# Pool-side pacing of the row gathers in the second and GAT layers, with a scratch tile for it

A Trainium2 kernel in raw Bass, reviewed for correctness before it was run.

## The reference

~~~python
import numpy as np
import jax
import jax.numpy as jnp
def _softmax(x, axis=-1):
    return jax.nn.softmax(x, axis=axis)
def _gelu(x):
    return jax.nn.gelu(x, approximate=True)
def _silu(x):
    return jax.nn.silu(x)
def _sigmoid(x):
    return jax.nn.sigmoid(x)
def _layernorm(x, axis=-1, eps=1e-05):
    m = jnp.mean(x, axis=axis, keepdims=True)
    v = jnp.var(x, axis=axis, keepdims=True)
    return (x - m) / jnp.sqrt(v + eps)
def _scatter_add(tgt, idx, src, axis=0):
    return tgt.at[idx].add(src)
def _segment_sum(src, seg, n):
    return jax.ops.segment_sum(src, seg, n)
kernel_name = 'mk_gnn_preln_d2_gnn_r8_703ef8'
def setup_inputs(seed: int=0):
    np.random.seed(seed)
    _w = jnp.asarray
    def _rec_inputs():
        import jax
        import jax.numpy as jnp
        _gk = jax.random.key(seed)
        x = -0.000124 + 1 * jax.random.normal(jax.random.fold_in(_gk, 1), (6250, 256), jnp.float32)
        _s = jax.random.randint(jax.random.fold_in(_gk, 2), (50000,), 0, 6250, jnp.int32)
        _d = jax.random.randint(jax.random.fold_in(_gk, 3), (50000,), 0, 6250, jnp.int32)
        _loop = jnp.arange(6250, dtype=jnp.int32)
        src = jnp.concatenate([_s, _d, _loop])
        dst = jnp.concatenate([_d, _s, _loop])
        _o = jnp.argsort(dst, stable=True)
        src = src[_o]
        dst = dst[_o]
        edge_weight = jax.random.uniform(jax.random.fold_in(_gk, 12), (106250,), jnp.float32, 0.0, 0.999999)
        return (x, src, dst, edge_weight)
    x, src, dst, edge_weight = _rec_inputs()
    def _L0_gnn_setup():
        import jax, jax.numpy as jnp
        import numpy as np
        N_NODES = 18870
        N_EDGES = 150000
        DIM = 256
        EPS = 1e-05
        def _layer_norm(x, g, b):
            mu = jnp.mean(x, axis=-1, keepdims=True)
            var = jnp.mean(jnp.square(x - mu), axis=-1, keepdims=True)
            return (x - mu) * jax.lax.rsqrt(var + EPS) * g + b
        def _gcn_conv(x, edge_index, edge_weight, W, b):
            n = x.shape[0]
            row, col = (edge_index[0], edge_index[1])
            loop = jnp.arange(n, dtype=row.dtype)
            row = jnp.concatenate([row, loop])
            col = jnp.concatenate([col, loop])
            ew = jnp.concatenate([edge_weight, jnp.ones((n,), dtype=x.dtype)])
            deg = jax.ops.segment_sum(ew, col, num_segments=n)
            dis = jnp.where(deg > 0, jax.lax.rsqrt(jnp.where(deg > 0, deg, 1.0)), 0.0)
            norm = dis[row] * ew * dis[col]
            h = x @ W.T
            msg = h[row] * norm[:, None]
            out = jax.ops.segment_sum(msg, col, num_segments=n)
            return out + b
        def _block(x, edge_index, edge_weight, g, bln, W, b):
            h = _layer_norm(x, g, bln)
            h = _gcn_conv(h, edge_index, edge_weight, W, b)
            h = jax.nn.relu(h)
            return x + h
        key = jax.random.key(seed)
        ks = jax.random.split(key, 8)
        s = 0.05
        return {'x': jax.random.normal(ks[0], (N_NODES, DIM), dtype=jnp.float32), 'edge_index': jax.random.randint(ks[1], (2, N_EDGES), 0, N_NODES, dtype=jnp.int64) if jax.config.jax_enable_x64 else jax.random.randint(ks[1], (2, N_EDGES), 0, N_NODES).astype(jnp.int32), 'edge_weight': jax.random.uniform(ks[2], (N_EDGES,), dtype=jnp.float32), 'ln6_g': jnp.ones((DIM,), jnp.float32), 'ln6_b': jnp.zeros((DIM,), jnp.float32), 'W6': jax.random.normal(ks[3], (DIM, DIM), jnp.float32) * s, 'b6': jnp.zeros((DIM,), jnp.float32), 'ln7_g': jnp.ones((DIM,), jnp.float32), 'ln7_b': jnp.zeros((DIM,), jnp.float32), 'W7': jax.random.normal(ks[4], (DIM, DIM), jnp.float32) * s, 'b7': jnp.zeros((DIM,), jnp.float32), 'Wp': jax.random.normal(ks[5], (DIM, DIM), jnp.float32) * s, 'bp': jnp.zeros((DIM,), jnp.float32)}
    _L0_gnn_all = _L0_gnn_setup()
    _L0_gnn_in = {k: v for k, v in _L0_gnn_all.items() if k in ('ln6_g', 'ln6_b', 'W6', 'b6', 'ln7_g', 'ln7_b', 'W7', 'b7', 'Wp', 'bp')}
    del _L0_gnn_all
    def _L1_gnn_setup():
        import jax, jax.numpy as jnp
        import numpy as np
        N = 1250
        E = 40000
        IN = 256
        H = 4
        C1 = 64
        C2 = 256
        def _segment_softmax(logits, seg, n):
            m = jax.lax.stop_gradient(jax.ops.segment_max(logits, seg, num_segments=n))
            e = jnp.exp(logits - m[seg])
            s = jax.ops.segment_sum(e, seg, num_segments=n)
            return e / (s[seg] + 1e-16)
        def _prelu(x, a):
            return jnp.where(x > 0, x, a * x)
        key = jax.random.key(seed)
        ks = jax.random.split(key, 12)
        g = lambda k, shp: jax.random.normal(k, shp, jnp.float32) * 0.05
        return {'x': jax.random.normal(ks[0], (N, IN), jnp.float32), 'edge_index': jax.random.randint(ks[1], (2, E), 0, N), 'gat_W': g(ks[2], (IN, H * C1)), 'att_src': g(ks[3], (H, C1)), 'att_dst': g(ks[4], (H, C1)), 'gat_bias': jnp.zeros((H * C1,), jnp.float32), 'prelu1_a': jnp.full((H * C1,), 0.25, jnp.float32), 'Wq': g(ks[5], (H * C1, C2)), 'bq': jnp.zeros((C2,), jnp.float32), 'Wk': g(ks[6], (H * C1, C2)), 'bk': jnp.zeros((C2,), jnp.float32), 'Wv': g(ks[7], (H * C1, C2)), 'bv': jnp.zeros((C2,), jnp.float32), 'Wskip': g(ks[8], (H * C1, C2)), 'bskip': jnp.zeros((C2,), jnp.float32), 'prelu2_a': jnp.full((C2,), 0.25, jnp.float32)}
    _L1_gnn_all = _L1_gnn_setup()
    _L1_gnn_in = {k: v for k, v in _L1_gnn_all.items() if k in ('gat_W', 'att_src', 'att_dst', 'gat_bias', 'prelu1_a', 'Wq', 'bq', 'Wk', 'bk', 'Wv', 'bv', 'Wskip', 'bskip', 'prelu2_a')}
    del _L1_gnn_all
    return {'x': x, 'src': src, 'dst': dst, 'edge_weight': edge_weight, 'L0_gnn_ln6_g': _L0_gnn_in['ln6_g'], 'L0_gnn_ln6_b': _L0_gnn_in['ln6_b'], 'L0_gnn_W6': _L0_gnn_in['W6'], 'L0_gnn_b6': _L0_gnn_in['b6'], 'L0_gnn_ln7_g': _L0_gnn_in['ln7_g'], 'L0_gnn_ln7_b': _L0_gnn_in['ln7_b'], 'L0_gnn_W7': _L0_gnn_in['W7'], 'L0_gnn_b7': _L0_gnn_in['b7'], 'L0_gnn_Wp': _L0_gnn_in['Wp'], 'L0_gnn_bp': _L0_gnn_in['bp'], 'L1_gnn_gat_W': _L1_gnn_in['gat_W'], 'L1_gnn_att_src': _L1_gnn_in['att_src'], 'L1_gnn_att_dst': _L1_gnn_in['att_dst'], 'L1_gnn_gat_bias': _L1_gnn_in['gat_bias'], 'L1_gnn_prelu1_a': _L1_gnn_in['prelu1_a'], 'L1_gnn_Wq': _L1_gnn_in['Wq'], 'L1_gnn_bq': _L1_gnn_in['bq'], 'L1_gnn_Wk': _L1_gnn_in['Wk'], 'L1_gnn_bk': _L1_gnn_in['bk'], 'L1_gnn_Wv': _L1_gnn_in['Wv'], 'L1_gnn_bv': _L1_gnn_in['bv'], 'L1_gnn_Wskip': _L1_gnn_in['Wskip'], 'L1_gnn_bskip': _L1_gnn_in['bskip'], 'L1_gnn_prelu2_a': _L1_gnn_in['prelu2_a']}
def reference(x, src, dst, edge_weight, L0_gnn_ln6_g, L0_gnn_ln6_b, L0_gnn_W6, L0_gnn_b6, L0_gnn_ln7_g, L0_gnn_ln7_b, L0_gnn_W7, L0_gnn_b7, L0_gnn_Wp, L0_gnn_bp, L1_gnn_gat_W, L1_gnn_att_src, L1_gnn_att_dst, L1_gnn_gat_bias, L1_gnn_prelu1_a, L1_gnn_Wq, L1_gnn_bq, L1_gnn_Wk, L1_gnn_bk, L1_gnn_Wv, L1_gnn_bv, L1_gnn_Wskip, L1_gnn_bskip, L1_gnn_prelu2_a):
    import jax
    import jax.numpy as jnp
    def _L0_gnn_ref(x, edge_index, edge_weight, ln6_g, ln6_b, W6, b6, ln7_g, ln7_b, W7, b7, Wp, bp):
        import jax, jax.numpy as jnp
        import numpy as np
        N_NODES = 18870
        N_EDGES = 150000
        DIM = 256
        EPS = 1e-05
        def _layer_norm(x, g, b):
            mu = jnp.mean(x, axis=-1, keepdims=True)
            var = jnp.mean(jnp.square(x - mu), axis=-1, keepdims=True)
            return (x - mu) * jax.lax.rsqrt(var + EPS) * g + b
        def _gcn_conv(x, edge_index, edge_weight, W, b):
            n = x.shape[0]
            row, col = (edge_index[0], edge_index[1])
            loop = jnp.arange(n, dtype=row.dtype)
            row = jnp.concatenate([row, loop])
            col = jnp.concatenate([col, loop])
            ew = jnp.concatenate([edge_weight, jnp.ones((n,), dtype=x.dtype)])
            deg = jax.ops.segment_sum(ew, col, num_segments=n)
            dis = jnp.where(deg > 0, jax.lax.rsqrt(jnp.where(deg > 0, deg, 1.0)), 0.0)
            norm = dis[row] * ew * dis[col]
            h = x @ W.T
            msg = h[row] * norm[:, None]
            out = jax.ops.segment_sum(msg, col, num_segments=n)
            return out + b
        def _block(x, edge_index, edge_weight, g, bln, W, b):
            h = _layer_norm(x, g, bln)
            h = _gcn_conv(h, edge_index, edge_weight, W, b)
            h = jax.nn.relu(h)
            return x + h
        x = _block(x, edge_index, edge_weight, ln6_g, ln6_b, W6, b6)
        x = _block(x, edge_index, edge_weight, ln7_g, ln7_b, W7, b7)
        return x @ Wp.T + bp
    def _L1_gnn_ref(x, edge_index, gat_W, att_src, att_dst, gat_bias, prelu1_a, Wq, bq, Wk, bk, Wv, bv, Wskip, bskip, prelu2_a):
        import jax, jax.numpy as jnp
        import numpy as np
        N = 1250
        E = 40000
        IN = 256
        H = 4
        C1 = 64
        C2 = 256
        def _segment_softmax(logits, seg, n):
            m = jax.lax.stop_gradient(jax.ops.segment_max(logits, seg, num_segments=n))
            e = jnp.exp(logits - m[seg])
            s = jax.ops.segment_sum(e, seg, num_segments=n)
            return e / (s[seg] + 1e-16)
        def _prelu(x, a):
            return jnp.where(x > 0, x, a * x)
        n = x.shape[0]
        loops = jnp.arange(n)
        src = jnp.concatenate([edge_index[0], loops])
        dst = jnp.concatenate([edge_index[1], loops])
        h = (x @ gat_W).reshape(n, H, C1)
        a_src = jnp.einsum('nhc,hc->nh', h, att_src)
        a_dst = jnp.einsum('nhc,hc->nh', h, att_dst)
        logits = jax.nn.leaky_relu(a_src[src] + a_dst[dst], negative_slope=0.2)
        alpha = _segment_softmax(logits, dst, n)
        msg = h[src] * alpha[:, :, None]
        x1 = jax.ops.segment_sum(msg, dst, num_segments=n).reshape(n, H * C1) + gat_bias
        x1 = _prelu(x1, prelu1_a)
        q = x1 @ Wq + bq
        k = x1 @ Wk + bk
        v = x1 @ Wv + bv
        s2, d2 = (edge_index[0], edge_index[1])
        scale = 1.0 / jnp.sqrt(jnp.float32(C2))
        logits2 = jnp.einsum('ec,ec->e', q[d2], k[s2]) * scale
        alpha2 = _segment_softmax(logits2, d2, n)
        out = jax.ops.segment_sum(v[s2] * alpha2[:, None], d2, num_segments=n)
        out = out + x1 @ Wskip + bskip
        return _prelu(out, prelu2_a)
    edge_index = jnp.stack([src, dst])
    h = jnp.maximum(_layernorm(x, axis=-1), 0.0)
    x = x + _L0_gnn_ref(h, edge_index, edge_weight, L0_gnn_ln6_g, L0_gnn_ln6_b, L0_gnn_W6, L0_gnn_b6, L0_gnn_ln7_g, L0_gnn_ln7_b, L0_gnn_W7, L0_gnn_b7, L0_gnn_Wp, L0_gnn_bp)
    h = jnp.maximum(_layernorm(x, axis=-1), 0.0)
    x = x + _L1_gnn_ref(h, edge_index, L1_gnn_gat_W, L1_gnn_att_src, L1_gnn_att_dst, L1_gnn_gat_bias, L1_gnn_prelu1_a, L1_gnn_Wq, L1_gnn_bq, L1_gnn_Wk, L1_gnn_bk, L1_gnn_Wv, L1_gnn_bv, L1_gnn_Wskip, L1_gnn_bskip, L1_gnn_prelu2_a)
    return x
_drawn_inputs = setup_inputs
def setup_inputs(seed=0):
    import zlib
    import numpy as np
    out = dict(_drawn_inputs(seed))
    spreads = {'L0_gnn_ln6_g': (1.0, 0.6),
     'L0_gnn_ln6_b': (0.0, 0.1),
     'L0_gnn_b6': (0.0, 0.1),
     'L0_gnn_ln7_g': (1.0, 0.6),
     'L0_gnn_ln7_b': (0.0, 0.1),
     'L0_gnn_b7': (0.0, 0.1),
     'L0_gnn_bp': (0.0, 0.1),
     'L1_gnn_gat_bias': (0.0, 0.1),
     'L1_gnn_prelu1_a': (0.25, 0.6),
     'L1_gnn_bq': (0.0, 2.0),
     'L1_gnn_bk': (0.0, 2.0),
     'L1_gnn_bv': (0.0, 0.1),
     'L1_gnn_bskip': (0.0, 0.1),
     'L1_gnn_prelu2_a': (0.25, 0.6)}
    factors = {'L1_gnn_att_src': 8.0, 'L1_gnn_att_dst': 29.269, 'L1_gnn_Wq': 21.854, 'L1_gnn_Wk': 8.0}
    for name, (base, spread) in spreads.items():
        noise = np.random.default_rng([zlib.crc32(name.encode()), seed]).standard_normal(out[name].shape)
        drawn = base * np.exp(spread * noise) if base else spread * noise
        out[name] = jnp.asarray(drawn.astype(out[name].dtype))
    for name, factor in factors.items():
        out[name] = (out[name] * factor).astype(out[name].dtype)
    return out
~~~

## The kernel before

This version passed the check below.

Parts that the change does not touch are left out, as marked.

~~~python
from contextlib import ExitStack
import concourse.bass as bass
from concourse import mybir
F32 = mybir.dt.float32
I32 = mybir.dt.int32
I16 = mybir.dt.int16
ALU = mybir.AluOpType
ACT = mybir.ActivationFunctionType
P = 128
N = 6250
E = 106250
D = 256
H = 4
HC = D // H
U = 8
GE = U * P
NG = -(-E // GE)
NC = NG * U
NT = -(-N // P)
NP = NT * P
NW = NP + P
ROW = 260
RW = D + 1
AGW = 264
AW = D + 3
SLOTS = P + 32
UW = 16
GW = UW * P
NGW = NC // UW
NBW = 4
QW = 4
NLOOP = 8
LN_EPS = 1e-5
BIG = 1.0e30
IOA = bass.IndirectOffsetOnAxis
TW = 6
NCH = -(-NC // P)
TABLE_BITS = (1 << 14) - 1
TABLE_FITS = "the table is worked out from the group's own destinations"
WINDOW_FITS = "a group's windows end less than P nodes after the next group's first node"
# ... lines 41 to 56 left out
def semaphores(nc, c, tag):
# ... lines 58 to 61 left out
    def sem(name):
        sems.append(nc.alloc_semaphore(tag + name))
# ... lines 64 to 75 left out
def first_layer(nc, m, a):
    TB = 4
    NTB = NGW // TB
    B = 16
    A = SLOTS // B
    LB = 7
    NLB = NT // LB
    CW = D + 1
    LD, ST, KN = 16, 32, 10
    NH = NBW * UW
    UB = UW // 4
    SD, QC, DC = D, D + 1, D + 2
    assert NTB * TB == NGW and NLB * LB == NT
    with ExitStack() as c:
        tag = "g1_"
        sb = lambda n, s, d=F32: c.enter_context(nc.sbuf_tensor(tag + n, s, d))
        sem = semaphores(nc, c, tag)
        psb = lambda n: c.enter_context(nc.psum_tensor(tag + n, [P, 512], F32))
        G = sb("G", [P, NBW, UW, AW])
# ... lines 95 to 126 left out
        with ExitStack() as rows_only:
            h = rows_only.enter_context(nc.sbuf_tensor(tag + "h", [P, NT, AW], F32))
# ... lines 129 to 131 left out
        psW = c.enter_context(nc.psum_tensor(tag + "psW", [P, 4, 512], F32))
# ... lines 133 to 151 left out
        WLOADS = ((m.w7, "W7T"), (m.wp, "WpT"), (m.wv, "Wv"), (m.wsk, "Wskip"))
        NWL = len(WLOADS) + len(m.ROWS) + 1
        turned_of = lambda b: (oh[:].rearrange("p u e -> p (u e)"), m.mk[:, 0:UW * P])[b % 2]
        @block.gpsimd
        def _(pool):
            nc.gpsimd.memset(m.ones[:], 1.0)
            nc.gpsimd.memset(m.eps[:], LN_EPS)
            nc.gpsimd.memset(m.ident[:], 0.0).then_inc(s_set, 1)
            pool.wait_ge(s_set, 1)
            nc.gpsimd.affine_select(out=m.ident[:], in_=m.ident[:], compare_op=ALU.not_equal, fill=1.0,
                                    base=0, pattern=[[-1, P]], channel_multiplier=1)
            nc.gpsimd.iota(m.iota[:], [[1, P]], base=0, channel_multiplier=0, allow_small_or_imprecise_dtypes=True)
            nc.gpsimd.iota(m.iotap[:], [[1, 1]], base=0, channel_multiplier=1, allow_small_or_imprecise_dtypes=True)
            nc.gpsimd.memset(stage[:], 0.0)
            nc.gpsimd.memset(al[:], 0.0)
            nc.gpsimd.memset(h[:, :, D:AW], 0.0)
            nc.gpsimd.memset(zrow[:], 0.0).then_inc(s_set, 1)
            nc.gpsimd.memset(acc, 0.0).then_inc(s_accz, 1)
            pool.wait_ge(s_si, 16)
            pool.wait_ge(s_z1, 16)
# ... lines 172 to 656 left out
                for i in tiles:
                    to = h[:, j * LB + i, 0:D]
                    last = nc.scalar.activation(to, to, ACT.Relu, scale=r[:, j % 2, i:i + 1], bias=nm[:, j % 2, i:i + 1],
                                                accum_out=hsum[:, j * LB + i:j * LB + i + 1])
                return last
            def deviation(j):
                act.wait_ge(s_var, j + 1)
                nc.scalar.activation(sd[:, j % 2], mv[:, :, 1], ACT.Sqrt, bias=m.eps[:, 0:1]).then_inc(s_sd, 1)
            def squares(j):
                act.wait_ge(s_nrm, j + 1)
                act.wait_ge(s_t1[j], 16)
                for t in range(j * LB, j * LB + LB):
                    last = nc.scalar.activation(h[:, t, 0:D], h[:, t, 0:D], ACT.Square, accum_out=hsq[:, t:t + 1])
                last.then_inc(s_sqr, 1)
            deviation(0)
            for j in range(NLB):
                act.wait_ge(s_nm, j + 1)
                normalise(j, range(0, LB - 2))
                if j + 1 < NLB:
                    deviation(j + 1)
                normalise(j, range(LB - 2, LB)).then_inc(s_nrm, 1)
            act.wait_ge(s_ct, 1)
            whole, over = NC // P, NC % P
            nc.scalar.activation(rr[:, 0:4, :].rearrange("p c e -> p (c e)"), psX[:], ACT.Copy)
            nc.scalar.activation(rr[:, 4:whole, :].rearrange("p c e -> p (c e)"), ps[:, 0:(whole - 4) * P], ACT.Copy)
            nc.scalar.activation(rr[0:over, whole, :], ps[0:over, (whole - 4) * P:(whole - 3) * P], ACT.Copy).then_inc(s_rr, 1)
            act.wait_ge(s_srt, 1)
            nc.scalar.activation(sr16[:], psT[0:NH, 0:P], ACT.Copy).then_inc(s_sr16, 1)
            for j in range(NLB):
                squares(j)
            act.wait_ge(s_fac, 1)
            nc.scalar.activation(facs[:, :, 0], hvar[:], ACT.Sqrt, bias=m.eps[:, 0:1]).then_inc(s_fsd, 1)
            act.wait_ge(s_sq, 1)
            nc.scalar.activation(dis[:], deg[:], ACT.Sqrt).then_inc(s_sq, 1)
            def node(n):
                act.wait_ge(s_turn, n + 1)
                hold(m, act)
                nc.scalar.activation(lt, psT[:, 0:D], ACT.Copy).then_inc(s_lt, 1)
                act.wait_ge(s_var1, n + 1)
                hold(m, act)
                nc.scalar.activation(sd1[:], mv1[:, 1:2], ACT.Sqrt, bias=m.eps[:, 0:1]).then_inc(s_dev, 1)
            act.wait_ge(s_tab, 1)
            act.sem_inc(s_ev, 1)
            with act.Fori(0, NGW) as k:
                nwin, past = load_pack(nc, m, act, k)
                base = past + k
                with act.Fori(0, nwin) as i:
                    w = base + i
                    node(w)
                    act.wait_ge(s_ohu, (w + 2) * UW)
                    hold(m, act)
                    nc.scalar.activation(stage[:], ps[:, 0:CW], ACT.Copy).then_inc(s_ev, 1)
                act.sem_inc(s_done, 1)
            base, = load_wide(nc, m, act, NGW, ("base",))
            node(base)
def second_layer(nc, m, a_in):
    tag = "g2_"
    table, resid = m.t2, m.x1
    bias = m.row("b7")
    LD, ST, KN = 48, 32, 5
    with ExitStack() as c:
        sb = lambda n, s, d=F32: c.enter_context(nc.sbuf_tensor(tag + n, s, d))
        sem = semaphores(nc, c, tag)
        psb = lambda n: c.enter_context(nc.psum_tensor(tag + n, [P, 512], F32))
        G = sb("G", [P, NBW, UW, D])
        oh, scol = sb("oh", [P, UW, P]), sb("scol", [P, 1])
        relx, stage = sb("relx", [P, UW]), sb("stage", [P, D])
        wx = sb("wx", [P, UW])
        own, rec, xin = sb("own", [P, D]), sb("rec", [P, RW]), sb("xin", [P, D])
        res, dis = rec[:, 0:D], rec[:, D:RW]
        a, o1r, o2, nb, xb = sb("a", [P, D]), sb("o1", [P, RW]), sb("o2", [P, D]), sb("nb", [P, D]), sb("xb", [P, D])
        o1 = o1r[:, 0:D]
        lt, t3 = sb("lt", [P, 3, D]), sb("t3", [P, AGW])
        st, mv, sd, rd = sb("st", [P, 6]), sb("mv", [P, 2]), sb("sd", [P, 1]), sb("rd", [P, 1])
        ps, psT, psO, psP, psG = (psb(n) for n in ("ps", "psT", "psO", "psP", "psG"))
        s_g = [[sem(f"gath{b}{q}") for q in range(UW // QW)] for b in range(NBW)]
        (s_zero, s_oh, s_ohu, s_scol, s_agg, s_ev, s_done, s_own, s_add, s_chain, s_turn, s_lt, s_prod,
         s_hid, s_turn2, s_lt2, s_prod2, s_var, s_dev, s_rd, s_nrm, s_turn3, s_lt3, s_prod3, s_res, s_st) = (sem(n) for n in (
             "zero", "oh", "ohu", "scol", "agg", "ev", "done", "own", "add", "chain", "turn", "lt", "prod",
             "hid", "turn2", "lt2", "prod2", "var", "dev", "rd", "nrm", "turn3", "lt3", "prod3", "res", "st"))
        nxtI, nxtF, d0f = sb("nxtI", [P, NGW], I32), sb("nxtF", [P, NGW]), sb("d0f", [1, NGW])
        endI, endF = sb("endI", [NGW, 4, P], I32), sb("endF", [NGW, 4, P])
        con, sgl, nex = sb("con", [NGW, P]), sb("sgl", [NGW, P]), sb("nex", [NGW, P])
        mks = sb("mks", [NGW, 3, P + 1])
        gw, gwT, att = sb("gw", [P, 2, D]), sb("gwT", [P, 2, D]), sb("att", [P, 2, 2 * H])
        wqT, wkb, bqc = sb("wqT", [P, 2, D]), sb("wkb", [P, 2, D + 1]), sb("bqc", [P, 2])
        s_ew, s_w, s_d0, s_rel, s_seg, s_pw, s_mst, s_mask = (sem(n) for n in ("ew", "w", "d0", "rel", "seg", "pw", "mst", "mask"))
        WLOADS = ((gw, "gat_W"), (gwT, "gat_WT"), (att, "att"), (wqT, "WqT"), (wkb, "WkTb"))
        block = c.enter_context(nc.Block())
        @block.gpsimd
        def _(pool):
            nc.gpsimd.memset(stage[:], 0.0).then_inc(s_zero, 1)
            for g in range(NGW):
                b = g % NBW
                if g >= NBW:
                    pool.wait_ge(s_done, g - NBW + 1)
                for u in range(UW):
                    pool.indirect_dma_start(G[:, b, u, :], None, table, IOA(ap=m.srcI[:, g * UW + u:g * UW + u + 1],
                                                                            axis=0)).then_inc(s_g[b][u // QW], 16)
        @block.sync
        def _(sp):
            def load(n, start):
                sp.dma_start(own[:], table[bass.ds(start, P), 0:D]).then_inc(s_own, 16)
                sp.dma_start(rec[:], resid[bass.ds(start, P), :]).then_inc(s_own, 16)
                sp.dma_start(xin[:], m.x[bass.ds(start, P), :]).then_inc(s_own, 16)
                sp.wait_ge(s_own, n * LD + LD)
                hold(m, sp)
            def store(n, start):
                sp.wait_ge(s_res, n + 1)
                sp.wait_ge(s_st, n * ST + ST)
                hold(m, sp)
                sp.dma_start(m.xa[bass.ds(start, P), :], o2[:]).then_inc(s_st, 16)
                sp.dma_start(m.t3[bass.ds(start, P), :], t3[:]).then_inc(s_st, 16)
            def turn(n, start, before):
                sp.wait_ge(s_hid, n + 1)
                hold(m, sp)
                load(n + 1, start)
                store(n, before)
            sp.sem_inc(s_st, ST)
            load(0, 0)
            sp.dma_start(nxtI[:], a_in["next_cols"]).then_inc(s_ew, 16)
            sp.dma_start(endI[:], a_in["ends"].rearrange("k g p -> g k p")).then_inc(s_ew, 16)
            for t_, n in WLOADS:
                sp.dma_start(t_[:], a_in[n].rearrange("(k p) n -> p k n", p=P)).then_inc(s_w, 16)
            with nc.allow_non_contiguous_dma(reason="a column of biases"):
                sp.dma_start(bqc[:], a_in["bq"].rearrange("(k p) -> p k", p=P)).then_inc(s_w, 16)
            sp.wait_ge(s_seg, 1)
            sp.dma_start(m.rmask.rearrange("(g e) -> g e", e=3 * (P + 1)), mks[:].rearrange("g k e -> g (k e)")).then_inc(s_mst, 16)
            with sp.Fori(0, NGW) as k:
                d0, last = load_wide(nc, m, sp, k, ("d0", "last"))
                nwin, past = load_pack(nc, m, sp, k)
                base = past + k
                turn(base, d0, last)
                with sp.If(nwin > 1):
                    with sp.Fori(1, nwin) as i:
                        turn(base + i, window_start(nc, d0, i), window_start(nc, d0, i - 1))
            base, last = load_wide(nc, m, sp, NGW, ("base", "last"))
            store(base, last)
            sp.wait_ge(s_st, (base + 2) * ST)
            hold(m, sp)
            sp.wait_ge(s_mst, 16)
        @block.vector
        def _(dve):
            y = Tally(dve, s_chain)
            def masks():
                x = Tally(dve, s_mask)
                nc.vector.tensor_copy(d0f[:], m.ctw[0:1, :].rearrange("a (g k) -> a g k", k=TW)[:, 0:NGW, 0]).then_inc(s_d0, 1)
                dve.wait_ge(s_ew, 32)
                grp = lambda t_: t_.rearrange("p (g u) -> p g u", u=UW)
                rel, lastE = grp(m.relW[:, 0:NC]), grp(m.lastE[:])
                x.chain(nc.vector.tensor_copy(nxtF[:], nxtI[:]))
                dve.wait_ge(s_rel, 1)
                x.chain(nc.vector.tensor_tensor(nxtF[:], nxtF[:], psG[:, 0:NGW], ALU.subtract))
                x.chain(nc.vector.tensor_tensor(lastE[:, :, 0:UW - 1], rel[:, :, 0:UW - 1], rel[:, :, 1:UW], ALU.not_equal))
                x.chain(nc.vector.tensor_tensor(lastE[:, :, UW - 1], rel[:, :, UW - 1], nxtF[:], ALU.not_equal))
                x.chain(nc.vector.memset(m.mk01, -BIG))
                x.chain(nc.vector.tensor_scalar(m.mk01[:, :, 0, 1:UW], lastE[:, :, 0:UW - 1], -BIG, None, ALU.mult))
                x.chain(nc.vector.tensor_scalar(m.mk01[:, :, 1, 1:UW], lastE[:, :, 0:UW - 1][:, :, ::-1], -BIG, None, ALU.mult))
                for j, e in ((0, 0), (1, UW - 1)):
                    x.chain(nc.vector.tensor_tensor(m.mkFL[:, :, j, :], rel, rel[:, :, e:e + 1].broadcast_to([P, NGW, UW]), ALU.not_equal))
                x.chain(nc.vector.tensor_scalar(m.mkFL, m.mkFL, -BIG, None, ALU.mult))
                x.chain(nc.vector.tensor_copy(endF[:], endI[:]))
                x.chain(nc.vector.tensor_tensor(con[:], endF[:, 0, :], endF[:, 2, :], ALU.is_equal))
                x.chain(nc.vector.tensor_tensor(sgl[:], endF[:, 0, :], endF[:, 1, :], ALU.is_equal))
                x.chain(nc.vector.tensor_tensor(nex[:], endF[:, 1, :], endF[:, 3, :], ALU.is_equal))
                x.chain(nc.vector.memset(mks[:], 0.0))
                x.chain(nc.vector.tensor_tensor(mks[:, 0, 0:P], con[:], sgl[:], ALU.mult))
                x.chain(nc.vector.tensor_tensor(mks[:, 1, 0:P], nex[:], sgl[:], ALU.mult))
                x.chain(nc.vector.tensor_copy(mks[:, 2, 0:P], con[:]))
                nc.vector.tensor_scalar(mks[:], mks[:], -1.0, BIG, ALU.add, ALU.mult).then_inc(s_seg, 1)
                gv = m.gw[:, :, 0:H * (HC + 1)].rearrange("p k (h c) -> p k h c", h=H)
                dve.wait_ge(s_pw, 1)
                for k in range(2):
# ... lines 830 to 948 left out
                                nc.tensor.matmul(ps[0:1, 0:D], scol[:], stage[:], start=False, stop=False)
                            if u % QW == 0:
                                pe.wait_ge(s_g[b][u // QW], t * (16 * QW) + 16 * QW)
                                pe.wait_ge(s_oh, w * UW + u + QW)
                            last = nc.tensor.matmul(ps[:, 0:D], oh[:, u, :], G[:, b, u, :], start=(u == 0), stop=(u == UW - 1))
                            if u % QW == QW - 1 and u < UW - 1:
                                last.then_inc(s_ohu, QW)
                        last.then_inc(s_ohu, QW)
                        for j in behind:
                            step(w, j)
            base, = load_wide(nc, m, pe, NGW, ("base",))
            for j in range(6):
                step(base, j)
        @block.scalar
        def _(act):
            def evict(n, r, ready, done):
                act.wait_ge(ready, n + 1)
                hold(m, act)
                nc.scalar.activation(lt[:, r, :], psT[:, 0:D], ACT.Copy).then_inc(done, 1)
            def node(n):
                evict(n, 0, s_turn, s_lt)
                evict(n, 1, s_turn2, s_lt2)
                act.wait_ge(s_var, n + 1)
                hold(m, act)
                nc.scalar.activation(sd[:], mv[:, 1:2], ACT.Sqrt, bias=m.eps[:, 0:1]).then_inc(s_dev, 1)
                evict(n, 2, s_turn3, s_lt3)
            def result(n):
                act.wait_ge(s_rd, n + 1)
                act.wait_ge(s_st, n * ST + ST)
                act.wait_ge(s_prod3, n + 1)
                hold(m, act)
                nc.scalar.activation(t3[:], psG[:, 0:AGW], ACT.Copy, scale=rd[:, 0:1]).then_inc(s_res, 1)
            act.wait_ge(s_zero, 1)
            act.sem_inc(s_ev, 1)
            with act.Fori(0, NGW) as k:
                nwin, past = load_pack(nc, m, act, k)
                base = past + k
                with act.Fori(0, nwin) as i:
                    w = base + i
                    node(w)
                    act.wait_ge(s_ohu, (w + 2) * UW)
                    hold(m, act)
                    nc.scalar.activation(stage[:], ps[:, 0:D], ACT.Copy).then_inc(s_ev, 1)
                    result(w)
                act.sem_inc(s_done, 1)
            base, = load_wide(nc, m, act, NGW, ("base",))
            node(base)
            result(base)
def gat_layer(nc, m):
    tag = "g3_"
    LD, ST, NQ = 16, 48, UW // QW
    GL = UW * 16
    SW = HC + 1
    with ExitStack() as c:
        sb = lambda n, s, d=F32: c.enter_context(nc.sbuf_tensor(tag + n, s, d))
        sem = semaphores(nc, c, tag)
        psb = lambda n, s: c.enter_context(nc.psum_tensor(tag + n, s, F32))
        G, Gp = sb("G", [P, NBW, UW, AGW]), sb("Gp", [P, 2, UW, AGW])
        oh, ohT = sb("oh", [P, 2, UW, P]), sb("ohT", [P, UW, P])
        relx, relz, scol, stage = sb("relx", [P, UW]), sb("relz", [P, UW]), sb("scol", [P, H]), sb("stage", [P, AGW])
        win, winx, mkr = sb("win", [P, 2, H]), sb("winx", [P, H]), sb("mkr", [H, 2, 3 * (P + 1)])
        relb = sb("relb", [P, 2, UW * P], I16)
        L, F, W, M, W2 = (sb(n, [P, H, UW]) for n in ("L", "F", "W", "M", "W2"))
        T, z, mkx = sb("T", [P, 2, H, UW]), sb("z", [P, H, UW + 1]), sb("mkx", [P, 2, H, UW])
        run, In, Lb, Out = sb("run", [H, P + 1]), sb("In", [H, P]), sb("Lb", [H, P + 1]), sb("Out", [H, P])
        pf, rec, e = sb("pf", [1, H]), sb("rec", [P, AGW]), sb("e", [P, 2, H])
        v, v2, t4, lt, q_ = sb("v", [P, D]), sb("v2", [P, D]), sb("t4r", [P, RW]), sb("lt", [P, 2, P]), sb("q", [P, RW])
        skip = sb("skip", [P, D])
        mx, ls, m2, ab, sm, rs = (sb(n, [P, H]) for n in ("mx", "ls", "m2", "ab", "sm", "rs"))
        psA, psP, ps, psN, psO, psR = (psb("psA", [P, 512]), psb("psP", [P, 512]), psb("ps", [P, 512]), psb("psN", [P, 512]),
                                       psb("psO", [P, 512]), psb("psR", [P, 512]))
        psW, psK = psb("psW", [P, 512]), psb("psK", [P, 512])
        psB = psR[:, 256:256 + 2 * H].rearrange("p (j h) -> p j h", j=2)
        psF = psN[:, 272:272 + H]
        p = psP[:, 0:H * UW].rearrange("p (h u) -> p h u", h=H)
        s_g = [sem(f"gath{b}") for b in range(NBW)]
        s_mk = [sem(f"mk{b}") for b in range(2)]
        s_win = [sem(f"win{b}") for b in range(2)]
        s_rb = [sem(f"rb{b}") for b in range(2)]
        (s_zero, s_relx, s_oh, s_hT, s_pa, s_aq, s_pw, s_agx, s_ev, s_scol, s_pf, s_mkx, s_L, s_F, s_s1, s_rt, s_run, s_Lb, s_In,
         s_s2, s_cpy, s_bt, s_edge, s_W2, s_M, s_z, s_exp, s_lastM, s_gp, s_xch, s_xoh, s_xpa, s_xpu, s_xwin, s_own,
         s_node, s_ex, s_exn, s_e, s_used, s_red, s_x1, s_turn, s_lt, s_prod, s_res, s_st) = (sem(n) for n in (
             "zero", "relx", "oh", "hT", "pa", "aq", "pw", "agx", "ev", "scol", "pf", "mkx", "L", "F", "s1", "rt", "run", "Lb", "In",
             "s2", "cpy", "bt", "edge", "W2", "M", "z", "exp", "lastM", "gp", "xch", "xoh", "xpa", "xpu", "xwin", "own",
             "node", "ex", "exn", "e", "used", "red", "x1", "turn", "lt", "prod", "res", "st"))
        block = c.enter_context(nc.Block())
        heads = lambda t_: t_.rearrange("p u (h c) -> p u h c", h=H)
        uh = lambda t_: t_.rearrange("p h u -> p u h")
        flat = lambda t_: t_.rearrange("p h u -> p (h u)")
        cols = lambda t_, k: t_[:, bass.ds(k * UW, UW)]
        KN = 9
        def passes(eng, body):
            body(0, 0, 0, 0, None)
            with nc.Fori(0, (NGW - 1) // NLOOP, engines=bass.OrderedEngineSet([eng.engine]), hint_back_edge=True) as t:
                past = None
                for j in range(1, NLOOP + 1):
                    past = body(t * NLOOP + j, t * (NLOOP // NBW) + j // NBW, t * (NLOOP // 2) + j // 2, j % NBW, past)
            past = None
            for k in range((NGW - 1) // NLOOP * NLOOP + 1, NGW + 1):
                past = body(k, k // NBW, k // 2, k % NBW, past)
        def parts(k):
            if not isinstance(k, int):
                return True, True, True
            return k < NGW, k >= 1, k + 1 < NGW
        @block.gpsimd
        def _(pool):
            nc.gpsimd.memset(run[:], -BIG)
            nc.gpsimd.memset(Lb[:], -BIG)
            nc.gpsimd.memset(t4[:], 1.0)
            nc.gpsimd.memset(stage[:], 0.0).then_inc(s_zero, 1)
            for g in range(NGW):
                b = g % NBW
                if g >= NBW:
                    pool.wait_ge(s_gp, (g - NBW + 1) * NQ)
                for u in range(UW):
                    pool.indirect_dma_start(G[:, b, u, :], None, m.t3, IOA(ap=m.srcI[:, g * UW + u:g * UW + u + 1],
                                                                           axis=0)).then_inc(s_g[b], 16)
        @block.sync
        def _(sp):
            def load(start):
                sp.dma_start(rec[:], m.t3[bass.ds(start, P), :]).then_inc(s_own, 16)
            def store(n, start):
                sp.wait_ge(s_res, n + 1)
                sp.wait_ge(s_st, n * ST + ST)
                hold(m, sp)
                sp.dma_start(m.t4[bass.ds(start, P), :], t4[:]).then_inc(s_st, 16)
                sp.dma_start(m.qk[bass.ds(start, P), :], q_[:]).then_inc(s_st, 16)
                sp.dma_start(m.sk[bass.ds(start, P), :], skip[:]).then_inc(s_st, 16)
            def turn(n, start, before):
                sp.wait_ge(s_used, n + 1)
                hold(m, sp)
                load(start)
                store(n, before)
            def places(k, b):
                sp.dma_start(relb[:, b % 2, :], m.relrow[bass.ds(k * (UW * P), UW * P)].partition_broadcast(P)).then_inc(s_rb[b % 2], 16)
            def window(k, r):
                d0, = load_wide(nc, m, sp, k, ("d0",))
                sp.dma_start(win[:, r, :], m.t3[bass.ds(d0, P), ROW:AGW]).then_inc(s_win[r], 16)
            def row_masks(k, r):
                sp.dma_start(mkr[:, r, :], m.rmask[bass.ds(k * (3 * (P + 1)), 3 * (P + 1))].partition_broadcast(H)).then_inc(s_mk[r], 16)
            def body(k, kq, kh, b, past):
                logits, agg, lead = parts(k)
                if lead:
                    if agg:
                        sp.wait_ge(s_s2, k)
                        hold(m, sp)
                    row_masks(k + 1, (b + 1) % 2)
                if not isinstance(k, int) or k + 2 < NGW:
                    sp.wait_ge(s_pa, k + 1)
                    hold(m, sp)
                    window(k + 2, b % 2)
                if logits:
                    d0, = load_wide(nc, m, sp, k, ("d0",))
                    nwin, xb = load_pack(nc, m, sp, k)
                    with sp.If(nwin > 1):
                        with sp.Fori(1, nwin) as i:
                            sp.wait_ge(s_xpa, xb + i)
                            hold(m, sp)
                            sp.dma_start(winx[:], m.t3[bass.ds(window_start(nc, d0, i), P), ROW:AGW]).then_inc(s_xwin, 16)
                if not isinstance(k, int) or k + 2 < NGW:
                    sp.wait_ge(s_s1, k + 1)
                    hold(m, sp)
                    places(k + 2, b)
                if agg:
                    d0, last = load_wide(nc, m, sp, k - 1, ("d0", "last"))
                    nwin, xb = load_pack(nc, m, sp, k - 1)
                    base = xb + (k - 1)
                    turn(base, d0, last)
                    with sp.If(nwin > 1):
                        with sp.Fori(1, nwin) as i:
                            turn(base + i, window_start(nc, d0, i), window_start(nc, d0, i - 1))
            sp.sem_inc(s_xpa, 1)
            sp.sem_inc(s_st, ST)
            for k in range(2):
                places(k, k)
                window(k, k)
            row_masks(0, 0)
            load(0)
            passes(sp, body)
            base, last = load_wide(nc, m, sp, NGW, ("base", "last"))
            store(base, last)
            sp.wait_ge(s_st, (base + 2) * ST)
            hold(m, sp)
        @block.vector
        def _(dve):
            y = Tally(dve, s_node)
            def one_hot(k, b, q):
                if not (isinstance(k, int) and k < 2):
                    dve.wait_ge(s_aq, (k - 2) * NQ + q + 1)
                    hold(m, dve)
                us = slice(q * QW, q * QW + QW)
# ... lines 1140 to 1238 left out
            def body(k, kq, kh, b, past):
# ... lines 1240 to 1256 left out
                if lead:
                    dve.wait_ge(s_oh, k * NQ + NQ)
                    hold(m, dve)
                    nc.vector.tensor_copy(relx[:], cols(m.relW, k + 1)).then_inc(s_relx, 1)
# ... lines 1261 to 1271 left out
                if lead:
                    if agg:
                        dve.wait_ge(s_agx, xb1 + 1)
                        hold(m, dve)
                    for q in range(NQ):
                        turned_hot(b + 1, (kh + b % 2) * 16 + 16, q)
                if agg:
# ... lines 1279 to 1301 left out
                if lead:
                    dve.wait_ge(s_relx, k + 2)
                    for q in range(NQ):
                        one_hot(k + 1, b + 1, q)
                if logits:
# ... lines 1307 to 1328 left out
                if logits:
                    if not (isinstance(k, int) and k < 2):
                        dve.wait_ge(s_aq, (k - 1) * NQ)
                    if agg:
                        dve.wait_ge(s_agx, xb1 + 1)
# ... lines 1334 to 1337 left out
                    hold(m, dve)
                    for q in range(NQ):
                        weigh(b, q)
                return nwin, xb
# ... lines 1342 to 1344 left out
            dve.wait_ge(s_relx, 1)
            for q in range(NQ):
                turned_hot(0, 16, q)
            for q in range(NQ):
                one_hot(0, 0, q)
            passes(dve, body)
# ... lines 1351 to 1353 left out
        def _(pe):
            def score(k, kh, b, q):
                if q == 0:
                    pe.wait_ge(s_win[b % 2], kh * 16 + 16)
                pe.wait_ge(s_hT, k * NQ + q + 1)
                hold(m, pe)
                for u in range(q * QW, q * QW + QW):
                    last = nc.tensor.matmul(psA[:, u * H:u * H + H], ohT[:, u, :], win[:, b % 2, :], start=True, stop=True)
                if q == NQ - 1:
                    last.then_inc(s_pa, 1)
            def node_turn(n):
# ... lines 1365 to 1379 left out
            def body(k, kq, kh, b, past):
# ... lines 1381 to 1386 left out
                def add(q):
                    if q == 0:
                        pe.wait_ge(s_ev, n1 + 1)
                        pe.wait_ge(s_pw, k)
                    pe.wait_ge(s_gp, (k - 1) * NQ + q + 1)
                    hold(m, pe)
                    for u in range(q * QW, q * QW + QW):
# ... lines 1394 to 1424 left out
                if agg:
                    for q in range(1, NQ):
                        add(q)
                if logits:
# ... lines 1429 to 1432 left out
                if lead:
                    for q in range(NQ):
                        score(k + 1, kh + (b % 2), b + 1, q)
                if logits:
# ... lines 1437 to 1451 left out
                return nwin, xb
            for q in range(NQ):
                score(0, 0, 0, q)
            passes(pe, body)
# ... lines 1456 to 1459 left out
        def _(act):
# ... lines 1461 to 1487 left out
            def body(k, kq, kh, b, past):
# ... lines 1489 to 1502 left out
                if logits:
# ... lines 1504 to 1509 left out
                    if not (isinstance(k, int) and k < 2):
                        act.wait_ge(s_aq, (k - 1) * NQ)
                    if agg:
                        act.wait_ge(s_agx, xb1 + 1)
                    hold(m, act)
                    nc.scalar.activation(heads(Gp[:, b % 2, :, 0:ROW])[:, :, :, HC], uh(z[:, :, 0:UW]), ACT.Exp).then_inc(s_pw, 1)
                if agg:
                    act.wait_ge(s_aq, k * NQ)
                    finish(n1)
                if agg:
# ... lines 1520 to 1540 left out
def transformer_layer(nc, m):
    tag = "g4_"
    LD, ST, NQ = 32, 16, UW // QW
    GL = QW * 16
    with ExitStack() as c:
        sb = lambda n, s, d=F32: c.enter_context(nc.sbuf_tensor(tag + n, s, d))
        sem = semaphores(nc, c, tag)
        psb = lambda n, s: c.enter_context(nc.psum_tensor(tag + n, s, F32))
        G = sb("G", [P, NBW, UW, RW])
# ... lines 1550 to 1562 left out
        psB, psF = psR[:, 256:258], psR[:, 272:273]
        s_g = [[sem(f"gath{b}{q}") for q in range(NQ)] for b in range(NBW)]
        s_mk = [sem(f"mk{b}") for b in range(2)]
        s_win = [sem(f"win{b}") for b in range(2)]
# ... lines 1567 to 1590 left out
        group = lambda k: min(k, NGW) if isinstance(k, int) else k
        @block.gpsimd
        def _(pool):
            nc.gpsimd.memset(run[:], -BIG)
            nc.gpsimd.memset(Lb[:], -BIG)
            nc.gpsimd.memset(stage[:], 0.0).then_inc(s_zero, 1)
            for g in range(NGW):
                b = g % NBW
                if g >= NBW:
                    pool.wait_ge(s_ok, g - NBW + 1)
                for u in range(UW):
                    if g >= NBW and u % QW == 0:
                        pool.wait_ge(s_aq, (g - NBW) * NQ + u // QW + 1)
                    pool.indirect_dma_start(G[:, b, u, :], None, m.t4, IOA(ap=m.srcI[:, g * UW + u:g * UW + u + 1],
                                                                           axis=0)).then_inc(s_g[b][u // QW], 16)
# ... lines 1606 to 1668 left out
        def _(dve):
# ... lines 1670 to 1804 left out
            def body(k, kq, kh, b, past):
# ... lines 1806 to 1817 left out
                for u in range(UW):
# ... lines 1819 to 1826 left out
                    if lead:
                        if u % QW == 0 and not (isinstance(k, int) and k < 3):
                            dve.wait_ge(s_aq, (k - 3) * NQ + q + 1)
                            hold(m, dve)
                        last = hot(b + 1, u)
# ... lines 1832 to 1845 left out
                    if lead and u == 7:
                        dve.wait_ge(s_oh, (k + 1) * NQ)
                        hold(m, dve)
                        nc.vector.tensor_copy(relx[:, r], cols(m.relW, k + 2)).then_inc(s_relx, 1)
# ... lines 1850 to 1883 left out
            dve.wait_ge(s_relx, 2)
            for q in range(NQ):
                turned_hot(0, 16, q)
            for u in range(UW):
# ... lines 1888 to 1894 left out
        def _(pe):
# ... lines 1896 to 1907 left out
            def body(k, kq, kh, b, past):
# ... lines 1909 to 1915 left out
                def score(u):
                    if u % QW == 0:
                        pe.wait_ge(s_hT, k * NQ + u // QW + 1)
                    if u >= 2 or not (isinstance(k, int) and k == 0):
                        pe.wait_ge(s_pu, k * UW + u - 1)
                    nc.tensor.matmul(psA[:, u % 2, 0:RW], ohT[:, u, :], win[:, r, :], start=True, stop=True).then_inc(s_pa, 1)
                def add(u):
                    if u % QW == 0:
                        pe.wait_ge(s_gp, (k - 2) * NQ + u // QW + 1)
                    if u == UW - 1:
                        pe.wait_ge(s_ev, n2 + 1)
# ... lines 1927 to 2001 left out
        def _(act):
# ... lines 2003 to 2016 left out
            def body(k, kq, kh, b, past):
# ... lines 2018 to 2039 left out
                if agg:
                    act.wait_ge(s_aq, (k - 1) * NQ)
                    finish(n2, r)
                if agg:
# ... lines 2044 to 2058 left out
def build(nc, a, out):
    with ExitStack() as c:
        sb = lambda n, s, d=F32: c.enter_context(nc.sbuf_tensor(n, s, d))
# ... lines 2062 to 2075 left out
        dram = lambda n, s: nc.dram_tensor(n, s, F32, kind="Internal").ap()
# ... lines 2077 to 2082 left out
        m.srow = nc.dram_tensor("srow", (NBW * UW * P,), I16, kind="Internal").ap()
        m.relrow = nc.dram_tensor("relrow", (NCH * P * P,), I16, kind="Internal").ap()
        m.held = {str(e.engine): c.enter_context(nc.semaphore(f"held{k}"))
                  for k, e in enumerate((nc.sync, nc.scalar, nc.vector, nc.tensor, nc.gpsimd))}
        with ExitStack() as first:
            sb = lambda n, s, d=F32: first.enter_context(nc.sbuf_tensor(n, s, d))
# ... lines 2089 to 2097 left out
def kernel(**inputs):
# ... lines 2099 to 2129 left out
    aps = {k[:-3]: nc.dram_tensor(k, v.shape, mybir.dt.from_np(v.dtype), kind="ExternalInput").ap() for k, v in ins.items()}
    out = nc.dram_tensor("out", (NW, D), F32, kind="ExternalOutput").ap()
# ... lines 2132 to 2134 left out
~~~

## The change

The Pool engine issues sixteen indirect gathers per group into a ring of four `G` buffers. The change spaces these out: from the fifth group on, Pool clears a small scratch slice before each quarter of four gathers, so that the descriptors go out in short bursts and other DMA traffic finds room between them. The scratch tile `rest` has one 256-column slice per quarter and nothing reads it. The gathers, their semaphores and the arithmetic stay as they were.

~~~diff
--- before.py
+++ after.py
@@ -728,8 +728,9 @@
         o1 = o1r[:, 0:D]
         lt, t3 = sb("lt", [P, 3, D]), sb("t3", [P, AGW])
         st, mv, sd, rd = sb("st", [P, 6]), sb("mv", [P, 2]), sb("sd", [P, 1]), sb("rd", [P, 1])
         ps, psT, psO, psP, psG = (psb(n) for n in ("ps", "psT", "psO", "psP", "psG"))
+        rest = sb("rest", [P, UW // QW, 256])
         s_g = [[sem(f"gath{b}{q}") for q in range(UW // QW)] for b in range(NBW)]
         (s_zero, s_oh, s_ohu, s_scol, s_agg, s_ev, s_done, s_own, s_add, s_chain, s_turn, s_lt, s_prod,
          s_hid, s_turn2, s_lt2, s_prod2, s_var, s_dev, s_rd, s_nrm, s_turn3, s_lt3, s_prod3, s_res, s_st) = (sem(n) for n in (
              "zero", "oh", "ohu", "scol", "agg", "ev", "done", "own", "add", "chain", "turn", "lt", "prod",
@@ -750,8 +751,10 @@
                 b = g % NBW
                 if g >= NBW:
                     pool.wait_ge(s_done, g - NBW + 1)
                 for u in range(UW):
+                    if g >= NBW and u % QW == 0:
+                        nc.gpsimd.memset(rest[:, u // QW], 0.0)
                     pool.indirect_dma_start(G[:, b, u, :], None, table, IOA(ap=m.srcI[:, g * UW + u:g * UW + u + 1],
                                                                             axis=0)).then_inc(s_g[b][u // QW], 16)
         @block.sync
         def _(sp):
@@ -1020,8 +1023,9 @@
         psW, psK = psb("psW", [P, 512]), psb("psK", [P, 512])
         psB = psR[:, 256:256 + 2 * H].rearrange("p (j h) -> p j h", j=2)
         psF = psN[:, 272:272 + H]
         p = psP[:, 0:H * UW].rearrange("p (h u) -> p h u", h=H)
+        rest = sb("rest", [P, NQ, 256])
         s_g = [sem(f"gath{b}") for b in range(NBW)]
         s_mk = [sem(f"mk{b}") for b in range(2)]
         s_win = [sem(f"win{b}") for b in range(2)]
         s_rb = [sem(f"rb{b}") for b in range(2)]
@@ -1060,8 +1064,10 @@
                 b = g % NBW
                 if g >= NBW:
                     pool.wait_ge(s_gp, (g - NBW + 1) * NQ)
                 for u in range(UW):
+                    if g >= NBW and u % QW == 0:
+                        nc.gpsimd.memset(rest[:, u // QW], 0.0)
                     pool.indirect_dma_start(G[:, b, u, :], None, m.t3, IOA(ap=m.srcI[:, g * UW + u:g * UW + u + 1],
                                                                            axis=0)).then_inc(s_g[b], 16)
         @block.sync
         def _(sp):
~~~

## The check

The check is the build for the chip, then a run in the instruction-level simulator with its race detector on. The run must end, and the outputs must be finite and agree with the reference within bounds. The ways it can end:

A. it passes
B. a data race: two accesses to the same memory (SBUF, PSUM or DRAM) that nothing orders, a PSUM bank conflict among them
C. a semaphore race: a wait that different increments can meet, or an increment or clear that is not ordered with a wait and can change what the wait sees
D. deadlock or hang: instructions wait on each other for ever, whether the build finds the cycle, the simulator stops, or the run times out
E. NaN or inf turns up in an output or on the way
F. wrong values: finite, but they differ from the reference by more than the check allows
G. a read of memory that was never written or still holds another tile's data, or an access out of bounds
H. the build refuses the kernel: no space, an operand or instruction that the hardware rules do not allow, or a check of the builder such as low-precision accumulation
I. the chip stops the program with an error

## The review, before the run

**Same-engine reuse of `rest` (least trust).** The only new memory traffic is `nc.gpsimd.memset(rest[:, u // QW], 0.0)`. `NGW` is 832 / 16 = 52 and `NBW` is 4, so groups 4 to 51 each write the four slices. That is 192 memsets per layer, and each slice is written 48 times.

Within one group the slices are disjoint. Across groups they are not: group 4 writes `rest[:, 0]` at u = 0, and group 5 writes the same bytes at its own u = 0. The memset carries no `then_inc`, and no wait names its completion.

The wait between the two is `pool.wait_ge(s_done, g - NBW + 1)`. At g = 5 it asks for 2, meaning groups 0 and 1 are finished. Neither group issued a memset. Even if a gather's completion is taken to imply the memset before it, the chain gather, PE, `s_done`, Pool covers group 4 only at g = 8. Groups 5, 6 and 7 have rewritten the slice by then.

The GAT layer has the same shape with `pool.wait_ge(s_gp, (g - NBW + 1) * NQ)`. Only Pool program order separates the writes.

Does program order suffice? On silicon each Q7 core owns its partitions and takes its instructions in order, so two equal memsets do no damage. The detector may be stricter, and the passing code orders its same-engine reuse explicitly:
- `memset(m.ident[:], 0.0).then_inc(s_set, 1)` is followed by `pool.wait_ge(s_set, 1)` before `affine_select` on the same partitions.
- `masks()` puts every write of `mks` and `m.mk01` that it later overwrites through `x.chain`.
- `dve.wait_ge(s_oh, k * NQ + NQ)` stands before `relx` is rewritten. That appears to be a write after reads by the same engine.

No visible non-PE code rewrites a buffer on program order alone. A detector that wants the earlier completion observed will report group 5's write against group 4's, first in `second_layer`. If it accepts in-order writes from one engine, the change passes.

**Layer end.** The last memset of group 51 has no signal, and its bytes may be reused by the next layer. Gathers follow it on Pool and the Block closes after it. This is a lesser doubt than the reuse.

**Gather ring.** `G[:, b]` is still guarded by `s_done` or `s_gp` before its first rewrite, and a memset only delays the gathers. Safe.

**Semaphores.** No increment or wait is added. `s_g[b][q]` in the second layer still gains 4 × 16 per group, matching `t * (16 * QW) + 16 * QW`. In the GAT layer `s_g[b]` still gains 16 × 16 per group, which is `GL`. Safe.

**Deadlock.** A memset waits for nothing, and Pool's position relative to its waits is unchanged. Safe.

**Space.** `rest` takes 4 × 256 × 4 = 4096 B per partition. In the GAT layer `G` is 67,584 B, `Gp` 33,792, `oh` and `ohT` 24,576 and `relb` 8192. With the small tiles this comes to about 150 KB. The persistent masks, indices, weights and rows look like roughly 50 KB, partly out of sight. The Trainium skill's SBUF page gives about 208 KiB usable, so it should fit with a few KB spare. The second layer is much smaller.

**Shapes and engine rules.** `UW // QW` is 4, so `u // QW` runs 0 to 3. `NQ` is defined before its use in `gat_layer`. The memset is fp32 into SBUF, so PSUM is not involved.

**Port contention.** Pool shares an SBUF port pair with VectorE, so a memset can block a two-port DVE operation or be blocked by one. That costs time only.

**Values and uninitialised reads.** Nothing reads `rest`, so no output can change and no NaN can come from it.

Chances: A 37%, B 52%, C 1%, D 2%, E 0.5%, F 1%, G 0.5%, H 5%, I 1%.
Forecast: B.

## The result

The version failed with a data race.

~~~text
RaceCondition: Single-core race (core 0)
WRITE(g2_rest) without proper synchronization with prior op WRITE(g2_rest) which is Pool instruction #914, but this WRITE is only synchronized with Pool instructions through #849.
Prior Instruction I-5481 :  PL Memset wait:S[g2_done]>=1 out=[dt.float32@g2_rest_set:[[1024, 128], [1, 256]]] mode=Const constant=0 
Current Instruction I-5534 :  PL Memset wait:S[g2_done]>=2 out=[dt.float32@g2_rest_set:[[1024, 128], [1, 256]]] mode=Const constant=0 
~~~

## The repair

A later version passed the same check. Against the failing version:

~~~diff
--- before.py
+++ after.py
@@ -724,18 +724,19 @@
         wx = sb("wx", [P, UW])
         own, rec, xin = sb("own", [P, D]), sb("rec", [P, RW]), sb("xin", [P, D])
         res, dis = rec[:, 0:D], rec[:, D:RW]
         a, o1r, o2, nb, xb = sb("a", [P, D]), sb("o1", [P, RW]), sb("o2", [P, D]), sb("nb", [P, D]), sb("xb", [P, D])
         o1 = o1r[:, 0:D]
         lt, t3 = sb("lt", [P, 3, D]), sb("t3", [P, AGW])
         st, mv, sd, rd = sb("st", [P, 6]), sb("mv", [P, 2]), sb("sd", [P, 1]), sb("rd", [P, 1])
         ps, psT, psO, psP, psG = (psb(n) for n in ("ps", "psT", "psO", "psP", "psG"))
         rest = sb("rest", [P, UW // QW, 256])
+        s_rest = sem("rest")
         s_g = [[sem(f"gath{b}{q}") for q in range(UW // QW)] for b in range(NBW)]
         (s_zero, s_oh, s_ohu, s_scol, s_agg, s_ev, s_done, s_own, s_add, s_chain, s_turn, s_lt, s_prod,
          s_hid, s_turn2, s_lt2, s_prod2, s_var, s_dev, s_rd, s_nrm, s_turn3, s_lt3, s_prod3, s_res, s_st) = (sem(n) for n in (
              "zero", "oh", "ohu", "scol", "agg", "ev", "done", "own", "add", "chain", "turn", "lt", "prod",
              "hid", "turn2", "lt2", "prod2", "var", "dev", "rd", "nrm", "turn3", "lt3", "prod3", "res", "st"))
         nxtI, nxtF, d0f = sb("nxtI", [P, NGW], I32), sb("nxtF", [P, NGW]), sb("d0f", [1, NGW])
         endI, endF = sb("endI", [NGW, 4, P], I32), sb("endF", [NGW, 4, P])
         con, sgl, nex = sb("con", [NGW, P]), sb("sgl", [NGW, P]), sb("nex", [NGW, P])
         mks = sb("mks", [NGW, 3, P + 1])
@@ -747,19 +748,21 @@
         @block.gpsimd
         def _(pool):
             nc.gpsimd.memset(stage[:], 0.0).then_inc(s_zero, 1)
             for g in range(NGW):
                 b = g % NBW
                 if g >= NBW:
                     pool.wait_ge(s_done, g - NBW + 1)
                 for u in range(UW):
                     if g >= NBW and u % QW == 0:
-                        nc.gpsimd.memset(rest[:, u // QW], 0.0)
+                        if g > NBW:
+                            pool.wait_ge(s_rest, (g - NBW - 1) * (UW // QW) + u // QW + 1)
+                        nc.gpsimd.memset(rest[:, u // QW], 0.0).then_inc(s_rest, 1)
                     pool.indirect_dma_start(G[:, b, u, :], None, table, IOA(ap=m.srcI[:, g * UW + u:g * UW + u + 1],
                                                                             axis=0)).then_inc(s_g[b][u // QW], 16)
         @block.sync
         def _(sp):
             def load(n, start):
                 sp.dma_start(own[:], table[bass.ds(start, P), 0:D]).then_inc(s_own, 16)
                 sp.dma_start(rec[:], resid[bass.ds(start, P), :]).then_inc(s_own, 16)
                 sp.dma_start(xin[:], m.x[bass.ds(start, P), :]).then_inc(s_own, 16)
                 sp.wait_ge(s_own, n * LD + LD)
@@ -1019,18 +1022,19 @@
         skip = sb("skip", [P, D])
         mx, ls, m2, ab, sm, rs = (sb(n, [P, H]) for n in ("mx", "ls", "m2", "ab", "sm", "rs"))
         psA, psP, ps, psN, psO, psR = (psb("psA", [P, 512]), psb("psP", [P, 512]), psb("ps", [P, 512]), psb("psN", [P, 512]),
                                        psb("psO", [P, 512]), psb("psR", [P, 512]))
         psW, psK = psb("psW", [P, 512]), psb("psK", [P, 512])
         psB = psR[:, 256:256 + 2 * H].rearrange("p (j h) -> p j h", j=2)
         psF = psN[:, 272:272 + H]
         p = psP[:, 0:H * UW].rearrange("p (h u) -> p h u", h=H)
         rest = sb("rest", [P, NQ, 256])
+        s_rest = sem("rest")
         s_g = [sem(f"gath{b}") for b in range(NBW)]
         s_mk = [sem(f"mk{b}") for b in range(2)]
         s_win = [sem(f"win{b}") for b in range(2)]
         s_rb = [sem(f"rb{b}") for b in range(2)]
         (s_zero, s_relx, s_oh, s_hT, s_pa, s_aq, s_pw, s_agx, s_ev, s_scol, s_pf, s_mkx, s_L, s_F, s_s1, s_rt, s_run, s_Lb, s_In,
          s_s2, s_cpy, s_bt, s_edge, s_W2, s_M, s_z, s_exp, s_lastM, s_gp, s_xch, s_xoh, s_xpa, s_xpu, s_xwin, s_own,
          s_node, s_ex, s_exn, s_e, s_used, s_red, s_x1, s_turn, s_lt, s_prod, s_res, s_st) = (sem(n) for n in (
              "zero", "relx", "oh", "hT", "pa", "aq", "pw", "agx", "ev", "scol", "pf", "mkx", "L", "F", "s1", "rt", "run", "Lb", "In",
              "s2", "cpy", "bt", "edge", "W2", "M", "z", "exp", "lastM", "gp", "xch", "xoh", "xpa", "xpu", "xwin", "own",
@@ -1060,19 +1064,21 @@
             nc.gpsimd.memset(Lb[:], -BIG)
             nc.gpsimd.memset(t4[:], 1.0)
             nc.gpsimd.memset(stage[:], 0.0).then_inc(s_zero, 1)
             for g in range(NGW):
                 b = g % NBW
                 if g >= NBW:
                     pool.wait_ge(s_gp, (g - NBW + 1) * NQ)
                 for u in range(UW):
                     if g >= NBW and u % QW == 0:
-                        nc.gpsimd.memset(rest[:, u // QW], 0.0)
+                        if g > NBW:
+                            pool.wait_ge(s_rest, (g - NBW - 1) * (UW // QW) + u // QW + 1)
+                        nc.gpsimd.memset(rest[:, u // QW], 0.0).then_inc(s_rest, 1)
                     pool.indirect_dma_start(G[:, b, u, :], None, m.t3, IOA(ap=m.srcI[:, g * UW + u:g * UW + u + 1],
                                                                            axis=0)).then_inc(s_g[b], 16)
         @block.sync
         def _(sp):
             def load(start):
                 sp.dma_start(rec[:], m.t3[bass.ds(start, P), :]).then_inc(s_own, 16)
             def store(n, start):
                 sp.wait_ge(s_res, n + 1)
                 sp.wait_ge(s_st, n * ST + ST)
~~~

## Which parts matter

Each of these was run through the same check:

- only the part of the repair at lines 733 to 733 (from `s_g = [[sem(f"gath{b}{q}") for q in range(UW // QW)] for b in range(NB`) of the failing version: failed with a data race, as before
- only the part of the repair at lines 1028 to 1028 (from `s_g = [sem(f"gath{b}") for b in range(NBW)]`) of the failing version: failed with a data race, as before
- the repair without its part at lines 756 to 756 (from `nc.gpsimd.memset(rest[:, u // QW], 0.0)`) of the failing version: failed with a data race, as before
- the repair without its part at lines 1069 to 1069 (from `nc.gpsimd.memset(rest[:, u // QW], 0.0)`) of the failing version: failed with a data race, as before

## Why

**The fault.** The change adds `nc.gpsimd.memset(rest[:, u // QW], 0.0)` to the Pool loops of `second_layer` and `gat_layer`. The memset signals nothing, and no wait names its completion. `rest` has one slice per quarter but no second copy per group, so each slice is written in every group from group 4 to group 51.

**How the message arises.** The only Pool wait in the second layer's loop is `pool.wait_ge(s_done, g - NBW + 1)`.

- At g = 4 it asks for 1, and the first instruction after it is the memset of slice 0. This is the tool's prior instruction, `wait:S[g2_done]>=1`.
- At g = 5 it asks for 2, and again the memset of slice 0 comes next. This is the current instruction, `wait:S[g2_done]>=2`.

Both write `[[1024, 128], [1, 256]]`: rows of 4 × 256 fp32, of which one slice is written. ScalarE raises `s_done` once per finished group, so the value 2 speaks for groups 0 and 1. Those groups issued gathers but no memset. What Pool has observed therefore ends before group 4's memset, which is the tool's "only synchronized with Pool instructions through #849" against #914. Pool program order was not accepted as ordering.

The GAT loop has the same shape. `pool.wait_ge(s_gp, (g - NBW + 1) * NQ)` asks for 8 at g = 5, which is again two groups of four.

**The repair.** Each layer gets a semaphore `s_rest`. Every memset of `rest` now ends in `.then_inc(s_rest, 1)`, and from group 5 on it is preceded by a wait for `(g - NBW - 1) * (UW // QW) + u // QW + 1`.

- The memset of group g, quarter q is increment number (g − 4) · 4 + q + 1.
- The wait asks for (g − 5) · 4 + q + 1, which is the memset of the same quarter one group earlier. That is exactly the prior writer of those bytes.
- Group 4 is the first writer of each slice and needs no wait, hence `if g > NBW`.

Only three memsets lie between the awaited one and the wait, so the gathers can still run ahead.

This is a real ordering of the two writes, not a way round the detector. As nothing in the printed code reads `rest`, it changes no output value.

**What the part runs decide.** Allocating the semaphore alone, in either layer, still fails. The repair without its memset part at line 756 fails, and so does the repair without the one at line 1069. Both layers therefore carry the fault, although the first message names only `g2_rest`. The allocations do nothing alone but supply the name that the other parts use.

**What is not settled.** The messages of the part runs are not printed, so the bytes named in the GAT run are inferred from the code. The increment without the wait was not run. No run shows whether the memsets help or cost time.

## On a chip

No harm is to be expected: both writes put 0.0 into bytes that nothing in the printed code reads. The Trainium skill's GPSIMD page says that each core owns its sixteen partitions and starts the next instruction after its share of the last; the hazard it names is reading partitions that another core wrote, which does not occur here. This rests on that page and the code; no chip run is shown.

## The review in hindsight

The forecast was right, and so was the place. The deciding step was to put numbers into the existing wait: "At g = 5 it asks for 2, meaning groups 0 and 1 are finished. Neither group issued a memset." The tool prints the waits of groups 4 and 5, 1 and 2, on `g2_rest`. The review also named the GAT loop as having the same fault, which the run without the part at line 1069 confirms.

The open question was whether Pool program order would be enough. The review could not settle it, and leaned on how the passing kernel treats same-engine reuse: the `s_set` wait before `affine_select`, and `x.chain` in `masks()`. That evidence pointed the right way, and 37% for A reflected that a rule of the detector was being inferred from habit in the code.

The lesser doubt, that the last memset has no signal before the layer ends, did not show up as a fault. In the repaired version no wait on `s_rest` covers the memsets of group 51, and it passes. There they do signal `s_rest`, so an end without a signal was not tested by itself.

## What to carry to other kernels

When a change adds a repeated write to a scratch buffer, count which earlier instruction the nearest wait really covers, even if the buffer is never read and one engine does all the writing. Here the check did not take Pool program order as ordering between two writes of the same bytes. Give the write its own increment, and check that each reuse waits for the number that the previous write of that slice produced. If anything reads the buffer, check the wait for those reads as well. When the same lines are added in two layers, repair both: the first message names only one.
